# A change to a kernel

A Trainium2 kernel in Tile for eight cores. Each change is traced through the code before it is run; then its result is given, and at the end why.

## The inputs

From the reference program:

~~~python
kernel_name = 'mk_macaron_d1_jaxref_r8_0dc3fc'
~~~

The reference program's inputs, by name, type and shape, before any split over the cores:

~~~text
L0_attn_hidden_states: bfloat16 [16, 256, 128]
L0_attn_Wq: bfloat16 [128, 128]
L0_attn_Wk: bfloat16 [128, 128]
L0_attn_Wv: bfloat16 [128, 128]
L0_attn_Wo: bfloat16 [128, 128]
L0_ffn_gate_w: bfloat16 [8, 128]
L0_ffn_expert_bias: bfloat16 [8]
L0_ffn_w1: bfloat16 [8, 128, 352]
L0_ffn_w2: bfloat16 [8, 352, 128]
L0_ffn_w3: bfloat16 [8, 128, 352]
~~~

## The kernel

This version passes the check below.

~~~python
import numpy as np
import concourse.tile as tile
import concourse.bass as bass
from concourse import mybir
from concourse.masks import make_identity
from concourse.libnrt import PhysicalAddress, logical_to_physical_core_id
from concourse.kernels.custom_comms.operand import get_peer_info
BF = mybir.dt.bfloat16
F32 = mybir.dt.float32
I32 = mybir.dt.int32
ACTF = mybir.ActivationFunctionType
ALU = mybir.AluOpType
AX = mybir.AxisListType
ET = mybir.EngineType
NE, D, HID = 8, 128, 352
KC = (128, 128, 96)
EPS = 1e-5
LNEXP = "natural_log_exp_and_others"
def input_shard_spec():
    return {"L0_attn_hidden_states": (("core_a", "core_b", "hbm"), None, None)}
def constants():
    t = np.zeros((128, 38), np.float32)
    for p in range(128):
        t[p, (p % 32) // 8] = 1.0
        t[p, 4:12] = np.arange(8) - 100
        t[p, 12:20] = 8.0 ** np.arange(8)
        t[p, 20] = p if p < 8 else 0
        for e in range(8):
            t[p, 21 + e] = 1.0 if p < e else (-100.0 if p == e else 0.0)
        t[p, 29] = 1.0
        if p < 8:
            t[p, 30 + p] = p
    return t
def drive(main, side, every=1):
    for _ in main:
        for _ in range(every):
            next(side, None)
    for _ in side:
        pass
def kernel(tc, ins, outs):
    nc = tc.nc
    x_d = ins["L0_attn_hidden_states"]
    out = outs[0]
    V, S, G, T = nc.vector, nc.scalar, nc.gpsimd, nc.tensor
    tab_d = nc.inline_tensor(constants(), name="ctab")
    with tc.sbuf_pool(name="const", bufs=1) as cp, tc.sbuf_pool(name="work", bufs=1) as wp, \
            tc.psum_pool(name="ps", bufs=1, reuse_waits="tile") as pp_, \
            tc.manual_schedule(engines={ET.PE, ET.DVE, ET.Activation}):
        nbufs = {"S": 4, "a": 1, "m": 1, "o": 1, "y": 1}
        turn = [0]
        def bank(shape, dt, tags):
            turn[0] += 1
            tag = tags[turn[0] % len(tags)]
            return pp_.tile(shape, dt, name="ps_" + tag, tag=tag, bufs=nbufs[tag])
        S.preload_act_table_set(LNEXP)
        xb = cp.tile([128, 4, D], BF, name="xb")
        nc.sync.dma_start(out=xb[:].rearrange("p (b c) d -> p b c d", b=2),
                          in_=x_d.rearrange("b (p c) d -> p b c d", c=2))
        gate = cp.tile([8, D], BF, name="gate")
        nc.scalar.dma_start(out=gate[:], in_=ins["L0_ffn_gate_w"][:, :])
        tab = cp.tile([128, 38], F32, name="tab")
        nc.scalar.dma_start(out=tab[:], in_=tab_d[:, :])
        bias = cp.tile([128, NE], BF, name="bias")
        nc.scalar.dma_start(out=bias[:], in_=ins["L0_ffn_expert_bias"].rearrange("(o e) -> o e", o=1).to_broadcast([128, NE]))
        w1 = cp.tile([128, NE, HID], BF, name="w1")
        w3 = cp.tile([128, NE, HID], BF, name="w3")
        w2 = cp.tile([128, NE, 3, D], BF, name="w2")
        for lo, hi_ in ((0, 4), (4, 8)):
            for t, nm in ((w1, "L0_ffn_w1"), (w3, "L0_ffn_w3")):
                nc.sync.dma_start(out=t[:, lo:hi_, :], in_=ins[nm][lo:hi_, :, :].rearrange("e d h -> d e h"))
            nc.sync.dma_start(out=w2[:, lo:hi_, 0:2, :],
                              in_=ins["L0_ffn_w2"][lo:hi_, 0:256, :].rearrange("e (p k) d -> p e k d", k=2))
            nc.sync.dma_start(out=w2[0:96, lo:hi_, 2, :],
                              in_=ins["L0_ffn_w2"][lo:hi_, 256:352, :].rearrange("e p d -> p e d"))
        wqkvo = cp.tile([128, 4, D], BF, name="wqkvo")
        for i, nm in enumerate(("Wq", "Wk", "Wv", "Wo")):
            nc.sync.dma_start(out=wqkvo[:, i, :], in_=ins["L0_attn_" + nm][:, :])
        ident = cp.tile([128, 128], BF, name="ident")
        make_identity(nc, ident[:])
        epst = cp.tile([128, 1], F32, name="epst")
        G.memset(epst[:], EPS)
        cb = cp.tile([128, 38], BF, name="cb")
        G.tensor_copy(cb[:], tab[:])
        hmask = tab[:, 0:4]
        iota = tab[:, 4:12]
        pow8 = tab[:, 12:20]
        ecol = cb[:, 20:21]
        tri = cb[:, 21:29]
        ones = cb[:, 29:30]
        ediag = cb[:, 30:38]
        zero = cp.tile([128, 512], BF, name="zero")
        G.memset(zero[:], 0.0)
        Pm = cp.tile([128, 8], BF, name="Pm")
        us = cp.tile([128, 1], BF, name="us")
        w8 = cp.tile([128, 1], BF, name="w8")
        sT = cp.tile([128, 512], BF, name="sT")
        for t in (Pm, us, w8, sT):
            G.memset(t[:], 0.0)
        vaug = [cp.tile([128, 2, 16, 9], BF, name="vaug%d" % b) for b in range(2)]
        for b in range(2):
            G.memset(vaug[b][:, :, :, 8:9], 1.0)
        gT = cp.tile([128, 2, NE], BF, name="gT")
        gW = cp.tile([128, 2, NE], BF, name="gW")
        x1T = [wp.tile([128, 512], BF, name="x1T%d" % b) for b in range(2)]
        wT = cp.tile([128, 4, D], BF, name="wT")
        hiT = wp.tile([128, 512], BF, name="hiT")
        hb = [wp.tile([128, 512], BF, name="hb%d" % k) for k in range(3)]
        xs = [wp.tile([128, 512], BF, name="xs%d" % i) for i in range(2)]
        ez = wp.tile([128, 4, NE], F32, name="ez")
        mk = wp.tile([128, 4, NE], BF, name="mk")
        wgt = wp.tile([128, 4, NE], BF, name="wgt")
        x1 = [wp.tile([128, 2, D], F32, name="x1_%d" % b) for b in range(2)]
        x2 = [wp.tile([128, 2, D], F32, name="x2_%d" % b) for b in range(2)]
        kT = [wp.tile([128, 256], BF, name="kT%d" % b) for b in range(2)]
        qm = [wp.tile([128, 4, 256], BF, name="qm%d" % b) for b in range(2)]
        mine = [wp.tile([128, 2, D], BF, name="mine%d" % b) for b in range(2)]
        every = [wp.tile([128, 8, 256], BF, name="every%d" % b) for b in range(2)]
        for b in range(2):
            G.memset(every[b][:], 0.0)
        ofin = [None, None]
        idle_bank = [None]
        def warm(n):
            for _ in range(n if idle_bank[0] is not None else 0):
                T.matmul(idle_bank[0][:], lhsT=ident[:], rhs=zero[:], start=True, stop=True, skip_group_check=True)
        def copy(eng):
            return S.copy if eng is S else eng.tensor_copy
        def rsqrt_act(var, n, tag):
            r = wp.tile([128, n], F32, name="rstd", tag=tag + "rs")
            S.activation(r[:], var, ACTF.Ln, bias=epst[:])
            S.activation(r[:], r[:], ACTF.Exp, scale=-0.5)
            return r
        def ln_stats(x, n, tag):
            st = wp.tile([128, n, 6], F32, name="st", tag=tag + "st")
            mv = wp.tile([128, n, 2], F32, name="mv", tag=tag + "mv")
            for c in range(n):
                V.bn_stats(st[:, c, :], x[:, c, :])
            for c in range(n):
                V.bn_aggr(mv[:, c, :], st[:, c, :])
            return mv
        def gate_prep(tags):
            gs = cp.tile([8, 1], F32, name="gs")
            V.tensor_reduce(gs[:], gate[:], axis=AX.X, op=ALU.add)
            V.tensor_scalar(gs[:], gs[:], 1.0 / D, None, op0=ALU.mult)
            gh = cp.tile([8, 2, D], BF, name="gh")
            V.tensor_scalar(gh[:, 0, :], gate[:], gs[:], None, op0=ALU.subtract)
            V.scalar_tensor_tensor(gh[:, 1, :], gate[:], gs[:], gh[:, 0, :], op0=ALU.subtract, op1=ALU.subtract)
            pg = bank([128, 2, NE], BF, tags)
            for i in range(2):
                T.transpose(pg[:, i, :], gh[:, i, :], ident[0:8, 0:8])
            V.tensor_copy(gT[:], pg[:])
        def bc(t, n):
            return t.unsqueeze(2).to_broadcast([128, n, NE])
        def transposes(srcs, dst, tags, ev):
            pt = bank([128, len(srcs) * 128], BF, tags)
            for i, s in enumerate(srcs):
                T.transpose(pt[:, i * 128:(i + 1) * 128], s, ident[:])
            warm(2)
            copy(ev)(dst, pt[:])
        def select(rstd, c0, n, key):
            cs = slice(c0, c0 + n)
            sm = wp.tile([128, n], F32, name="sm", tag=key + "sm")
            V.tensor_reduce(sm[:], ez[:, cs, :], axis=AX.X, op=ALU.add)
            sel = wp.tile([128, n, NE], F32, name="sel", tag=key + "sel")
            for c in range(n):
                V.scalar_tensor_tensor(sel[:, c, :], bias[:], sm[:, c:c + 1], ez[:, c0 + c, :], op0=ALU.mult, op1=ALU.add)
            top = wp.tile([128, n, 8], F32, name="top", tag=key + "top")
            for c in range(n):
                V.max(top[:, c, :], sel[:, c, :])
            V.tensor_tensor(mk[:, cs, :], sel[:], top[:, :, 1:2].to_broadcast([128, n, NE]), op=ALU.is_ge)
            rr = wp.tile([128, n], F32, name="rr", tag=key + "rr")
            V.reciprocal(rr[:], sm[:])
            V.tensor_tensor(rr[:], rr[:], rstd[:], op=ALU.mult)
            return rr
        def weigh(rr, c0, n):
            for c in range(n):
                V.scalar_tensor_tensor(wgt[:, c0 + c, :], ez[:, c0 + c, :], rr[:, c:c + 1], mk[:, c0 + c, :],
                                       op0=ALU.mult, op1=ALU.mult)
        def listing(rr, c0, n, key, tags, ev, res):
            pc = bank([8, 1], F32, tags)
            for c in range(4):
                T.matmul(pc[:], lhsT=mk[:, c, :], rhs=ones, start=c == 0, stop=c == 3)
            warm(1)
            V.tensor_scalar(us[0:8, :], pc[:], 0.5, None, op0=ALU.is_gt)
            weigh(rr, c0, n)
            px = bank([8, 1], F32, tags)
            T.matmul(px[:], lhsT=tri, rhs=us[:], start=True, stop=True)
            ps = bank([8, 512], BF, tags)
            for c in range(4):
                T.transpose(ps[:, c * 128:(c + 1) * 128], wgt[:, c, :], ident[:])
            warm(1)
            junk = wp.tile([8, 8], F32, name="junk", tag=key + "junk")
            with nc.allow_low_precision(reason="powers of eight"):
                V.scalar_tensor_tensor(junk[:], iota[0:8, :], px[:], pow8[0:8, :],
                                       op0=ALU.is_equal, op1=ALU.mult, accum_out=w8[0:8, :])
            V.tensor_scalar(Pm[0:8, :], iota[0:8, :], px[:], None, op0=ALU.is_equal)
            copy(ev)(sT[0:8, :], ps[:])
            pl = bank([1, 16], F32, tags)
            T.matmul(pl[:, 0:1], lhsT=w8[:], rhs=ecol, start=True, stop=True)
            warm(1)
            li = wp.tile([1, 1], I32, name="li", tag=key + "li")
            V.tensor_copy(li[:], pl[:, 0:1])
            res.append(li)
        def first_router(res, tags):
            xT = wp.tile([128, 512], BF, name="xT")
            transposes([xb[:, c, :] for c in range(4)], xT[:], tags, S)
            mv = ln_stats(xb, 4, "r1")
            gate_prep(tags)
            rstd = rsqrt_act(mv[:, :, 1], 4, "r1")
            lg = bank([128, 4, NE], F32, tags)
            for c in range(4):
                for j in range(2):
                    T.matmul(lg[:, c, :], lhsT=xT[:, c * 128:(c + 1) * 128], rhs=gT[:, j, :], start=j == 0, stop=j == 1)
            warm(4)
            m = wp.tile([128, 4], F32, name="m", tag="r1m")
            V.tensor_reduce(m[:], lg[:], axis=AX.X, op=ALU.max)
            z = wp.tile([128, 4, NE], F32, name="z", tag="r1z")
            V.tensor_tensor(z[:], lg[:], bc(m[:], 4), op=ALU.subtract)
            V.tensor_tensor(z[:], z[:], bc(rstd[:], 4), op=ALU.mult)
            hi = wp.tile([128, 4, D], BF, name="hi", tag="r1hi")
            for c in range(4):
                V.tensor_scalar(hi[:, c, :], xb[:, c, :], mv[:, c, 0:1], None, op0=ALU.subtract)
            S.activation(ez[:], z[:], ACTF.Exp)
            S.preload_act_table(ACTF.Silu)
            transposes([hi[:, c, :] for c in range(4)], hiT[:], tags, S)
            listing(select(rstd, 0, 4, "r1"), 0, 4, "r1", tags, S, res)
        def gate_parts(b, tags):
            xh = wp.tile([128, 2, D], BF, name="xh", tag="xh", bufs=2)
            xl = wp.tile([128, 2, D], BF, name="xl", tag="xl", bufs=2)
            G.tensor_copy(xh[:], x1[b][:])
            G.tensor_tensor(xl[:], x1[b][:], xh[:], op=ALU.subtract)
            yield
            transposes([xh[:, 0, :], xh[:, 1, :], xl[:, 0, :], xl[:, 1, :]], x1T[b][:], tags, V)
        def gate_through_wo(tags):
            pg = bank([128, NE], F32, tags)
            for j in range(2):
                T.matmul(pg[:], lhsT=wqkvo[:, 3, :], rhs=gT[:, j, :], start=j == 0, stop=j == 1)
            V.tensor_copy(gW[:, 0, :], pg[:])
            V.tensor_tensor(gW[:, 1, :], pg[:], gW[:, 0, :], op=ALU.subtract)
        def second(b, tags, ev, res, then_silu):
            key = "s%d" % b
            o = ofin[b]
            rl = wp.tile([128, 2, 16, 1], F32, name="rl", tag="rl", bufs=2)
            V.reciprocal(rl[:], o[:, :, :, 8:9])
            ao = wp.tile([128, 2, 16, 8], BF, name="ao", tag="ao", bufs=2)
            V.tensor_tensor(ao[:].rearrange("p a h d -> p (a h) d"), o[:].rearrange("p a h d -> p (a h) d")[:, :, 0:8],
                            rl[:].rearrange("p a h d -> p (a h) d").to_broadcast([128, 32, 8]), op=ALU.mult)
            yield
            aoT = wp.tile([128, 256], BF, name="aoT", tag="aoT", bufs=2)
            transposes([ao[:, sc, :, :].rearrange("p h d -> p (h d)") for sc in range(2)], aoT[:], tags, ev)
            yield
            py = bank([128, 2, D], F32, tags)
            for sc in range(2):
                T.matmul(py[:, sc, :], lhsT=aoT[:, sc * 128:(sc + 1) * 128], rhs=wT[:, 3, :], start=True, stop=True)
            lg = bank([128, 2, NE], F32, ["y"])
            for c in range(2):
                xh, xl, at = (t[:, o_ + c * 128:o_ + (c + 1) * 128] for t, o_ in ((x1T[b], 0), (x1T[b], 256), (aoT, 0)))
                terms = [(xh, gT, 0), (xh, gT, 1), (xl, gT, 0), (at, gW, 0), (at, gW, 1)]
                for i, (l, g, j) in enumerate(terms):
                    T.matmul(lg[:, c, :], lhsT=l, rhs=g[:, j, :], start=i == 0, stop=i == 4)
            warm(4)
            V.tensor_tensor(x2[b][:], py[:], x1[b][:], op=ALU.add)
            mv = ln_stats(x2[b], 2, key)
            yield
            rstd = rsqrt_act(mv[:, :, 1], 2, key)
            m = wp.tile([128, 2], F32, name="m", tag=key + "m")
            V.tensor_reduce(m[:], lg[:], axis=AX.X, op=ALU.max)
            z = wp.tile([128, 2, NE], F32, name="z", tag=key + "z")
            V.tensor_tensor(z[:], lg[:], bc(m[:], 2), op=ALU.subtract)
            hi = wp.tile([128, 2, D], BF, name="hi", tag=key + "hi")
            if then_silu:
                V.tensor_tensor(z[:], z[:], bc(rstd[:], 2), op=ALU.mult)
            for c in range(2):
                V.tensor_scalar(hi[:, c, :], x2[b][:, c, :], mv[:, c, 0:1], None, op0=ALU.subtract)
            if not then_silu:
                yield
                V.tensor_tensor(z[:], z[:], bc(rstd[:], 2), op=ALU.mult)
                yield
            S.activation(ez[:, 2 * b:2 * b + 2, :], z[:], ACTF.Exp)
            if then_silu:
                S.preload_act_table(ACTF.Silu)
            pt = bank([128, 256], BF, tags)
            for c in range(2):
                T.transpose(pt[:, c * 128:(c + 1) * 128], hi[:, c, :], ident[:])
            warm(4)
            yield
            rr = select(rstd, 2 * b, 2, key)
            if then_silu:
                copy(ev)(hiT[:, b * 256:(b + 1) * 256], pt[:])
                listing(rr, 2, 2, key, tags, S, res)
            else:
                yield
                copy(ev)(hiT[:, b * 256:(b + 1) * 256], pt[:])
                weigh(rr, 0, 2)
        why = "expert numbers and their count, made on chip from one-hot rows"
        def ffn(li, tags, yout):
            def scaled(i):
                sb = bank([128, 512], F32, tags)
                T.matmul(sb[:], lhsT=Pm[:, i:i + 1].to_broadcast([128, 128]), rhs=sT[:], start=True, stop=True)
                if i:
                    sc = wp.tile([128, 512], BF, name="sc", tag="sc", bufs=2)
                    S.copy(sc[:], sb[:])
                    return sc
                return sb
            def scale(i, sb):
                V.tensor_tensor(xs[i % 2][:], hiT[:], sb[:], op=ALU.mult)
            scale(0, scaled(0))
            W = nc.values_load(li[0:1, 0:1], engines=[ET.PE, ET.DVE, ET.Activation], min_val=0, max_val=8 ** 8 - 1,
                               skip_runtime_bounds_check_because=why)
            ids = [(W >> (3 * i)) & 7 for i in range(8)]
            y = bank([128, 4, D], F32, ["y"])
            yout.append(y)
            def mm2(e, k, first):
                M = KC[k]
                for c in range(4):
                    T.matmul(y[:, c, :], lhsT=hb[k][0:M, c * 128:(c + 1) * 128],
                             rhs=w2[0:M, bass.ds(e, 1), k, :].rearrange("p o d -> p (o d)"),
                             start=first and k == 0 and c == 0, stop=True, skip_group_check=True)
            def block(i):
                sb = None
                for k in range(3):
                    M = KC[k]
                    pair = tuple(bank([128, 512], F32, tags) for _ in range(2))
                    for dst, w in zip(pair, (w1, w3)):
                        wk = w[:, bass.ds(ids[i], 1), k:256:2] if k < 2 else w[:, bass.ds(ids[i], 1), 256:352]
                        T.matmul(dst[0:M, :], lhsT=wk.rearrange("p o d -> p (o d)"), rhs=xs[i % 2][:], start=True, stop=True)
                    sl = wp.tile([128, 512], BF, name="sl", tag="sl", bufs=3)
                    S.activation(sl[0:M, :], pair[0][0:M, :], ACTF.Silu)
                    if k == 0 and i < 7:
                        sb = scaled(i + 1)
                    if i > 0:
                        mm2(ids[i - 1], k, i == 1)
                    if k == 1 and i < 7:
                        scale(i + 1, sb)
                    V.tensor_tensor(hb[k][0:M, :], sl[0:M, :], pair[1][0:M, :], op=ALU.mult)
                    yield
            def deep(i):
                with tc.If(W > 8 ** i - 1, preferred_fallthrough_block=False) as c:
                    for _ in block(i):
                        pass
                    if i < 7:
                        deep(i + 1)
                    else:
                        for k in range(3):
                            mm2(ids[7], k, False)
                with c.Else():
                    for k in range(3):
                        mm2(ids[i - 1], k, False)
            yield
            yield from block(0)
            yield from block(1)
            yield from block(2)
            deep(3)
        def prep(b, y, tags, idle):
            V.scalar_tensor_tensor(x1[b][:], y[:, 2 * b:2 * b + 2, :], 0.5, xb[:, 2 * b:2 * b + 2, :], op0=ALU.mult, op1=ALU.add)
            mv = ln_stats(x1[b], 2, "at%d" % b)
            yield
            rstd = rsqrt_act(mv[:, :, 1], 2, "at%d" % b)
            yield
            xn = wp.tile([128, 2, D], BF, name="xn", tag="xn", bufs=2)
            for c in range(2):
                V.tensor_scalar(xn[:, c, :], x1[b][:, c, :], mv[:, c, 0:1], rstd[:, c:c + 1], op0=ALU.subtract, op1=ALU.mult)
            yield
            xnT = wp.tile([128, 256], BF, name="xnT", tag="xnT", bufs=2)
            transposes([xn[:, 0, :], xn[:, 1, :]], xnT[:], tags, S if idle else V)
            yield
            pq = bank([128, 256], F32, tags)
            pk = bank([128, 256], F32, tags)
            T.matmul(pq[:], lhsT=wT[:, 0, :], rhs=xnT[:], start=True, stop=True)
            T.matmul(pk[:], lhsT=wT[:, 1, :], rhs=xnT[:], start=True, stop=True)
            qT = wp.tile([128, 256], BF, name="qT", tag="qT", bufs=2)
            V.tensor_copy(qT[:], pq[:])
            copy(S if idle else V)(kT[b][:], pk[:])
            if not idle:
                yield
            for j in range(4):
                V.tensor_scalar(qm[b][:, j, :], qT[:], hmask[:, j:j + 1], None, op0=ALU.mult)
            yield
            pv = bank([128, 2, D], F32, tags)
            for c in range(2):
                T.matmul(pv[:, c, :], lhsT=xnT[:, c * 128:(c + 1) * 128], rhs=wT[:, 2, :], start=True, stop=True)
            V.tensor_copy(vaug[b][:, :, :, 0:8], pv[:].rearrange("p c (h d) -> p c h d", d=8))
        def attn():
            tiles = [(b, n, tci, gi) for b in range(2) for n in range(4) for tci in range(2) for gi in range(2)]
            sps, pts = {}, {}
            def score(t):
                b, n, tci, gi = tiles[t]
                g = n % 2 * 2 + gi
                r = slice(32 * g, 32 * g + 32)
                sps[t] = bank([128, 2, 256], F32, ["S"])
                T.matmul(sps[t][:], lhsT=kT[b][r, tci * 128: tci * 128 + 128],
                         rhs=qm[b][r, n // 2 * 2:n // 2 * 2 + 2, :], start=True, stop=True)
            def pv(b, n, q):
                gi, jj = q // 2, q % 2
                h = 4 * (n % 2 * 2 + gi) + 2 * (n // 2) + jj
                first = n == 0 and q == 0
                if first:
                    ofin[b] = bank([128, 2, 16, 9], F32, ["o"])
                o = ofin[b]
                for sc in range(2):
                    for tci in range(2):
                        T.matmul(o[:, sc, h, :], lhsT=pts[b, n, tci, gi][:, jj, sc * 128:(sc + 1) * 128],
                                 rhs=vaug[b][:, tci, h, :], start=first and sc == 0 and tci == 0,
                                 stop=tci == 1, skip_group_check=True)
            for t in range(4):
                score(t)
            yield
            for t in range(32):
                b, n, tci, gi = tiles[t]
                pe = wp.tile([128, 2, 256], BF, name="pe", tag="pe", bufs=12)
                S.activation(pe[:], sps[t][:], ACTF.Exp, scale=float(1 / np.sqrt(8)))
                pts[tiles[t]] = pe
                if t % 2:
                    for u in (t + 3, t + 4):
                        if u < 32:
                            score(u)
                    if t % 16 >= 4:
                        for u in (t - 5, t - 4):
                            pv(u // 16, u % 16 // 4, u % 4)
                if t == 15 or t == 31:
                    for u in range(t - 3, t + 1):
                        pv(b, 3, u % 4)
                yield
        def chain(*gens):
            for g in gens:
                yield from g
        def step(g, n=1):
            for _ in range(n):
                next(g, None)
        wide = ["S", "S", "S", "S", "a", "m", "o"]
        busy = ["m", "a"]
        r1 = []
        idle_bank[0] = bank([128, 512], F32, ["y"])
        warm(2)
        first_router(r1, ["m", "o", "S"])
        idle_bank[0] = None
        ys = []
        f0 = ffn(r1[0], wide, ys)
        step(f0, 7)
        pw = bank([128, 512], BF, ["o"])
        for i in range(4):
            T.transpose(pw[:, i * 128:(i + 1) * 128], wqkvo[:, i, :], ident[:])
        S.copy(wT[:], pw[:])
        gate_through_wo(["m"])
        step(f0, 99)
        S.preload_act_table_set(LNEXP)
        at = attn()
        p0 = prep(0, ys[0], ["m", "o", "a"], True)
        p1 = chain(prep(1, ys[0], busy, False), gate_parts(1, busy))
        g0 = gate_parts(0, busy)
        r2 = []
        step(p0, 3)
        step(p1)
        step(p0, 2)
        step(at)
        step(p0, 9)
        step(at, 3)
        step(p1)
        step(at, 2)
        step(g0)
        for _ in range(6):
            step(p1)
            step(at, 1)
        step(g0)
        step(p1, 9)
        step(at, 5)
        s0 = second(0, busy, V, r2, False)
        for n in (2, 1, 3, 1, 1, 1, 2, 1, 1, 1):
            step(s0)
            step(at, n)
        ys, ys2 = [], []
        step(at, 99)
        step(s0, 99)
        idle_bank[0] = bank([128, 512], F32, ["S"])
        warm(2)
        s1 = second(1, ["m", "o", "a"], V, r2, True)
        step(s1, 99)
        idle_bank[0] = None
        f1 = ffn(r2[0], wide, ys2)
        step(f1, 99)
        for b in range(2):
            V.scalar_tensor_tensor(mine[b][:], ys2[0][:, 2 * b:2 * b + 2, :], 0.5, x2[b][:], op0=ALU.mult, op1=ALU.add)
        ov = out.rearrange("(r b) (p c) d -> b r p c d", b=2, c=2)
        with tc.collective(replica_groups=[list(range(8))], shared_outs=[e[:] for e in every], sems=2) as cc:
            for arm in tc.SwitchCoreId([ET.Pool]):
                me = arm.logical % 8
                first = arm.logical - me
                chip = [PhysicalAddress.from_phys(logical_to_physical_core_id(first + r, arm.node_id_4),
                                                  node_id=arm.node_id_4) for r in range(8)]
                to = get_peer_info(chip[me], chip[0])
                for b in range(2):
                    cc.remote_dma(every[b][:, me, :], mine[b][:].rearrange("p c d -> p (c d)"), remote_sem=cc.sems[b],
                                  pid=chip[0].pnc, routing_id=chip[0].rid, dma_engine_mask=to.peer_dma_mask)
                if me == 0:
                    n = sum(bin(get_peer_info(c, chip[0]).peer_dma_mask).count("1") for c in chip)
                    for b in range(2):
                        cc.wait_inc(cc.sems[b], n, acquire=[every[b][:]])
        for b in range(2):
            ev_ = every[b][:].rearrange("p r (c d) -> p r c d", c=2)
            for h, eng in enumerate((nc.sync, S)):
                eng.dma_start(out=ov[b, 4 * h:4 * h + 4].rearrange("r p c d -> p r (c d)"),
                              in_=ev_[:, 4 * h:4 * h + 4].rearrange("p r c d -> p r (c d)"))
~~~

## The check

Each version is built for the chip and then run in the instruction-level simulator with its race detector on. The run must end, and the outputs must be finite and agree with the reference within bounds. A version can fail by a data race, a semaphore race, a deadlock, NaN or inf, wrong values, a read of memory that it has not written, or a refusal by the build. The simulator fills memory that was never written with NaN and refuses most reads of bytes that still belong to an earlier tile. Tile gives a tile its slot at its first write; tiles of one tag take their slots in the order in which the code first writes them, while other ready work may be reordered; a deadlock over slots is found when the kernel is built.

## Change 1, to the kernel above

~~~diff
--- before.py
+++ after.py
@@ -15,11 +15,12 @@
 NE, D, HID = 8, 128, 352
 KC = (128, 128, 96)
 EPS = 1e-5
+LIMIT = 255.0 * 2 ** 16
 LNEXP = "natural_log_exp_and_others"
 def input_shard_spec():
     return {"L0_attn_hidden_states": (("core_a", "core_b", "hbm"), None, None)}
 def constants():
-    t = np.zeros((128, 38), np.float32)
+    t = np.zeros((128, 39), np.float32)
     for p in range(128):
         t[p, (p % 32) // 8] = 1.0
         t[p, 4:12] = np.arange(8) - 100
@@ -28,6 +29,7 @@
         for e in range(8):
             t[p, 21 + e] = 1.0 if p < e else (-100.0 if p == e else 0.0)
         t[p, 29] = 1.0
+        t[p, 38] = -LIMIT
         if p < 8:
             t[p, 30 + p] = p
     return t
@@ -58,7 +60,7 @@
                           in_=x_d.rearrange("b (p c) d -> p b c d", c=2))
         gate = cp.tile([8, D], BF, name="gate")
         nc.scalar.dma_start(out=gate[:], in_=ins["L0_ffn_gate_w"][:, :])
-        tab = cp.tile([128, 38], F32, name="tab")
+        tab = cp.tile([128, 39], F32, name="tab")
         nc.scalar.dma_start(out=tab[:], in_=tab_d[:, :])
         bias = cp.tile([128, NE], BF, name="bias")
         nc.scalar.dma_start(out=bias[:], in_=ins["L0_ffn_expert_bias"].rearrange("(o e) -> o e", o=1).to_broadcast([128, NE]))
@@ -79,7 +81,7 @@
         make_identity(nc, ident[:])
         epst = cp.tile([128, 1], F32, name="epst")
         G.memset(epst[:], EPS)
-        cb = cp.tile([128, 38], BF, name="cb")
+        cb = cp.tile([128, 39], BF, name="cb")
         G.tensor_copy(cb[:], tab[:])
         hmask = tab[:, 0:4]
         iota = tab[:, 4:12]
@@ -88,6 +90,7 @@
         tri = cb[:, 21:29]
         ones = cb[:, 29:30]
         ediag = cb[:, 30:38]
+        huge = cb[:, 38:39]
         zero = cp.tile([128, 512], BF, name="zero")
         G.memset(zero[:], 0.0)
         Pm = cp.tile([128, 8], BF, name="Pm")
@@ -118,6 +121,7 @@
         for b in range(2):
             G.memset(every[b][:], 0.0)
         ofin = [None, None]
+        unsafe = [None, None]
         idle_bank = [None]
         def warm(n):
             for _ in range(n if idle_bank[0] is not None else 0):
@@ -194,11 +198,17 @@
                                        op0=ALU.is_equal, op1=ALU.mult, accum_out=w8[0:8, :])
             V.tensor_scalar(Pm[0:8, :], iota[0:8, :], px[:], None, op0=ALU.is_equal)
             copy(ev)(sT[0:8, :], ps[:])
-            pl = bank([1, 16], F32, tags)
-            T.matmul(pl[:, 0:1], lhsT=w8[:], rhs=ecol, start=True, stop=True)
+            pl = bank([1, 65], F32, tags)
+            for b in range(2 if unsafe[0] is not None else 0):
+                T.matmul(pl[:, 32 * b + 1:32 * b + 33], lhsT=huge, rhs=unsafe[b][:], start=b == 0, stop=True,
+                         skip_group_check=True)
+            T.matmul(pl[:, 0:1], lhsT=w8[:], rhs=ecol, start=unsafe[0] is None, stop=True, skip_group_check=True)
             warm(1)
             li = wp.tile([1, 1], I32, name="li", tag=key + "li")
-            V.tensor_copy(li[:], pl[:, 0:1])
+            if unsafe[0] is None:
+                V.tensor_copy(li[:], pl[:, 0:1])
+            else:
+                V.tensor_reduce(li[:], pl[:], axis=AX.X, op=ALU.max)
             res.append(li)
         def first_router(res, tags):
             xT = wp.tile([128, 512], BF, name="xT")
@@ -236,11 +246,17 @@
                 T.matmul(pg[:], lhsT=wqkvo[:, 3, :], rhs=gT[:, j, :], start=j == 0, stop=j == 1)
             V.tensor_copy(gW[:, 0, :], pg[:])
             V.tensor_tensor(gW[:, 1, :], pg[:], gW[:, 0, :], op=ALU.subtract)
-        def second(b, tags, ev, res, then_silu):
+        def second(b, tags, ev, res, then_silu, guard=True):
             key = "s%d" % b
             o = ofin[b]
             rl = wp.tile([128, 2, 16, 1], F32, name="rl", tag="rl", bufs=2)
             V.reciprocal(rl[:], o[:, :, :, 8:9])
+            if guard:
+                cl = wp.tile([128, 2, 16, 1], F32, name="cl", tag="cl")
+                G.tensor_scalar(cl[:], rl[:], 1e-30, 1e20, op0=ALU.max, op1=ALU.min)
+                G.tensor_tensor(cl[:], cl[:], rl[:], op=ALU.subtract)
+                unsafe[b] = wp.tile([128, 32], BF, name="unsafe%d" % b)
+                G.tensor_scalar(unsafe[b][:], cl[:].rearrange("p a h d -> p (a h d)"), 0.0, 1.0, op0=ALU.is_equal, op1=ALU.subtract)
             ao = wp.tile([128, 2, 16, 8], BF, name="ao", tag="ao", bufs=2)
             V.tensor_tensor(ao[:].rearrange("p a h d -> p (a h) d"), o[:].rearrange("p a h d -> p (a h) d")[:, :, 0:8],
                             rl[:].rearrange("p a h d -> p (a h) d").to_broadcast([128, 32, 8]), op=ALU.mult)
@@ -251,7 +267,7 @@
             py = bank([128, 2, D], F32, tags)
             for sc in range(2):
                 T.matmul(py[:, sc, :], lhsT=aoT[:, sc * 128:(sc + 1) * 128], rhs=wT[:, 3, :], start=True, stop=True)
-            lg = bank([128, 2, NE], F32, ["y"])
+            lg = bank([128, 2, NE], F32, ["y" if guard else "S"])
             for c in range(2):
                 xh, xl, at = (t[:, o_ + c * 128:o_ + (c + 1) * 128] for t, o_ in ((x1T[b], 0), (x1T[b], 256), (aoT, 0)))
                 terms = [(xh, gT, 0), (xh, gT, 1), (xl, gT, 0), (at, gW, 0), (at, gW, 1)]
@@ -292,10 +308,11 @@
                 copy(ev)(hiT[:, b * 256:(b + 1) * 256], pt[:])
                 weigh(rr, 0, 2)
         why = "expert numbers and their count, made on chip from one-hot rows"
-        def ffn(li, tags, yout):
+        def ffn(li, tags, yout, otherwise=None):
+            pick = Pm if li is not None else ident
             def scaled(i):
                 sb = bank([128, 512], F32, tags)
-                T.matmul(sb[:], lhsT=Pm[:, i:i + 1].to_broadcast([128, 128]), rhs=sT[:], start=True, stop=True)
+                T.matmul(sb[:], lhsT=pick[:, i:i + 1].to_broadcast([128, 128]), rhs=sT[:], start=True, stop=True)
                 if i:
                     sc = wp.tile([128, 512], BF, name="sc", tag="sc", bufs=2)
                     S.copy(sc[:], sb[:])
@@ -304,11 +321,14 @@
             def scale(i, sb):
                 V.tensor_tensor(xs[i % 2][:], hiT[:], sb[:], op=ALU.mult)
             scale(0, scaled(0))
-            W = nc.values_load(li[0:1, 0:1], engines=[ET.PE, ET.DVE, ET.Activation], min_val=0, max_val=8 ** 8 - 1,
-                               skip_runtime_bounds_check_because=why)
-            ids = [(W >> (3 * i)) & 7 for i in range(8)]
-            y = bank([128, 4, D], F32, ["y"])
-            yout.append(y)
+            if li is not None:
+                W = nc.values_load(li[0:1, 0:1], engines=[ET.PE, ET.DVE, ET.Activation], min_val=0, max_val=2 ** 31 - 1,
+                                   skip_runtime_bounds_check_because=why)
+                ids = [(W >> (3 * i)) & 7 for i in range(8)]
+                yout.append(bank([128, 4, D], F32, ["y"]))
+            else:
+                ids = list(range(8))
+            y = yout[0]
             def mm2(e, k, first):
                 M = KC[k]
                 for c in range(4):
@@ -342,6 +362,9 @@
                     else:
                         for k in range(3):
                             mm2(ids[7], k, False)
+                        if otherwise is not None:
+                            with tc.If(W > int(LIMIT) - 1, preferred_fallthrough_block=False):
+                                otherwise()
                 with c.Else():
                     for k in range(3):
                         mm2(ids[i - 1], k, False)
@@ -349,7 +372,13 @@
             yield from block(0)
             yield from block(1)
             yield from block(2)
-            deep(3)
+            if li is not None:
+                deep(3)
+            else:
+                for i in range(3, 8):
+                    yield from block(i)
+                for k in range(3):
+                    mm2(7, k, False)
         def prep(b, y, tags, idle):
             V.scalar_tensor_tensor(x1[b][:], y[:, 2 * b:2 * b + 2, :], 0.5, xb[:, 2 * b:2 * b + 2, :], op0=ALU.mult, op1=ALU.add)
             mv = ln_stats(x1[b], 2, "at%d" % b)
@@ -420,6 +449,28 @@
                     for u in range(t - 3, t + 1):
                         pv(b, 3, u % 4)
                 yield
+        def attn_with_max(b):
+            ofin[b] = o = bank([128, 2, 16, 9], F32, ["o"])
+            first = True
+            for g in range(4):
+                r = slice(32 * g, 32 * g + 32)
+                for j in range(4):
+                    for sc in range(2):
+                        ss = slice(sc * 128, sc * 128 + 128)
+                        s_ = bank([128, 256], F32, ["S"])
+                        T.matmul(s_[:], lhsT=qm[b][r, j, ss], rhs=kT[b][r, :], start=True, stop=True)
+                        top = wp.tile([128, 1], F32, name="rowmax", tag="rowmax", bufs=2)
+                        V.tensor_reduce(top[:], s_[:], axis=AX.X, op=ALU.max)
+                        V.tensor_scalar(top[:], top[:], -float(1 / np.sqrt(8)), None, op0=ALU.mult)
+                        p_ = wp.tile([128, 256], BF, name="prow", tag="prow", bufs=2)
+                        S.activation(p_[:], s_[:], ACTF.Exp, scale=float(1 / np.sqrt(8)), bias=top[:])
+                        pT = wp.tile([128, 256], BF, name="pT", tag="pT", bufs=2)
+                        transposes([p_[:, 0:128], p_[:, 128:256]], pT[:], ["m", "a"], V)
+                        for tci in range(2):
+                            T.matmul(o[:, sc, 4 * g + j, :], lhsT=pT[:, tci * 128:(tci + 1) * 128],
+                                     rhs=vaug[b][:, tci, 4 * g + j, :], start=first, stop=tci == 1,
+                                     skip_group_check=True)
+                            first = False
         def chain(*gens):
             for g in gens:
                 yield from g
@@ -475,11 +526,21 @@
         s1 = second(1, ["m", "o", "a"], V, r2, True)
         step(s1, 99)
         idle_bank[0] = None
-        f1 = ffn(r2[0], wide, ys2)
+        def from_attention():
+            S.preload_act_table_set(LNEXP)
+            for b in range(2):
+                attn_with_max(b)
+                for _ in second(b, ["m", "a"], V, [], b == 1, False):
+                    pass
+            for _ in ffn(None, wide, ys2):
+                pass
+        f1 = ffn(r2[0], wide, ys2, from_attention)
         step(f1, 99)
         for b in range(2):
             V.scalar_tensor_tensor(mine[b][:], ys2[0][:, 2 * b:2 * b + 2, :], 0.5, x2[b][:], op0=ALU.mult, op1=ALU.add)
         ov = out.rearrange("(r b) (p c) d -> b r p c d", b=2, c=2)
+        for b in range(2):
+            (nc.sync, S)[b].dma_start(out=ov[b, 0], in_=mine[b][:])
         with tc.collective(replica_groups=[list(range(8))], shared_outs=[e[:] for e in every], sems=2) as cc:
             for arm in tc.SwitchCoreId([ET.Pool]):
                 me = arm.logical % 8
@@ -487,15 +548,17 @@
                 chip = [PhysicalAddress.from_phys(logical_to_physical_core_id(first + r, arm.node_id_4),
                                                   node_id=arm.node_id_4) for r in range(8)]
                 to = get_peer_info(chip[me], chip[0])
-                for b in range(2):
+                for b in range(2 if me else 0):
                     cc.remote_dma(every[b][:, me, :], mine[b][:].rearrange("p c d -> p (c d)"), remote_sem=cc.sems[b],
                                   pid=chip[0].pnc, routing_id=chip[0].rid, dma_engine_mask=to.peer_dma_mask)
                 if me == 0:
-                    n = sum(bin(get_peer_info(c, chip[0]).peer_dma_mask).count("1") for c in chip)
+                    cc.wait_entry_barrier(synchronizes=[])
+                    n = sum(bin(get_peer_info(c, chip[0]).peer_dma_mask).count("1") for c in chip[1:])
                     for b in range(2):
                         cc.wait_inc(cc.sems[b], n, acquire=[every[b][:]])
         for b in range(2):
             ev_ = every[b][:].rearrange("p r (c d) -> p r c d", c=2)
             for h, eng in enumerate((nc.sync, S)):
-                eng.dma_start(out=ov[b, 4 * h:4 * h + 4].rearrange("r p c d -> p r (c d)"),
-                              in_=ev_[:, 4 * h:4 * h + 4].rearrange("p r c d -> p r (c d)"))
+                lo, hi_ = ((1, 4), (4, 8))[h]
+                eng.dma_start(out=ov[b, lo:hi_].rearrange("r p c d -> p r (c d)"),
+                              in_=ev_[:, lo:hi_].rearrange("p r c d -> p r (c d)"))
~~~

### Trace

1. Hunks in order.
 - `LIMIT` = 255·65536 = 16711680; the constant table grows to 39 columns, with column 38 = `-LIMIT`; `tab` and `cb` follow, and `huge` is a new view.
 - `unsafe` list added.
 - `listing`: `pl` is [1,65] (260 B, one bank), with two more matmuls and a max reduce into `li`.
 - `second`: Pool ops on `rl` make `cl` and `unsafe[b]`; `lg` uses tag "S" when unguarded.
 - `ffn`: `li` may be None, `max_val` rises, and an inner `tc.If` calls `otherwise`.
 - `attn_with_max`: tags "o", "S", "m", "a"; new SBUF tags rowmax, prow, pT.
 - `from_attention` is passed to `f1`.
 - Tail: `mine` goes directly to `ov[b, 0]`, core 0 sends nothing, an explicit entry barrier is added, `n` sums over `chip[1:]`, and the last stores start at rank 1.

2. Is `-LIMIT` exact in `cb`, which is BF? 255 takes eight significant bits and the rest is a power of two, so bf16 holds it. `G.tensor_copy(cb[:], tab[:])` writes all 39 columns after the DMA of `tab`, whose shape matches `constants()`.

3. The flag. For an ordinary sum, `rl` lies within 1e-30..1e20, so max then min return `rl`, the subtract gives 0, and `is_equal` then minus 1 gives 0. For an infinity the difference is not 0, giving -1; NaN compares unequal, also -1. `cl` and `rl` are SBUF tiles, so Pool touches no PSUM. Where a Pool op reads `cl`, it reads partitions its own cores wrote, and the shape is [128,32] throughout. `unsafe0` and `unsafe1` are separately named, like `x1_0` and `x1_1`. The single `cl` slot passes from b=0 to b=1 after its last Pool read. No hazard here.

4. Accumulation in `pl`. With guards set: b=0 writes columns 1–32 with `start=True`, b=1 writes 33–64 with `start=False`, and column 0 is written with `start=False`. Does column 0 add to stale data? The Trainium skill's PSUM page says a `first_mm` matmul clears the bits of the whole 2 KiB bank in the written quadrants, so the two later writes find clear bits and overwrite. The columns are disjoint: 1+32+32 = 65, every column the reduce reads is written. `warm(1)` goes to the idle bank, a different "S" slot held at that time; `pl` comes from "m", "o" or "a". In the first call `unsafe[0]` is None, so `start` is True and only column 0 is copied out.

5. Does `listing` ever run with only one flag set? `second(0, ..., False)` ends in `weigh` and never calls it; `second(1, ..., True)` sets `unsafe[1]` first. Both exist.

6. Values of W. The normal largest list is all eight experts ascending, octal 76543210 = 16434824, below 16711680, so the inner test `W > int(LIMIT) - 1` is false. A flagged column gives n·LIMIT, n ≤ 128: at most 2139095040, below 2^31, and exact in fp32. Then W exceeds 8^7-1, so every `deep` test is taken and `& 7` keeps each id in 0..7. No out-of-bounds index on either path. The reduce is a maximum, not an accumulation, with a 4-byte SBUF output, so the conversion loses nothing. How the builder treats an int32 reduce output is not printed.

7. The rare block must build even if not executed. Banks: S 4 plus a, m, o, y = 8. `attn_with_max(0)` takes "o"; scores rotate through "S"; transposes use "m"/"a". `second(0, ["m","a"])` reads o. The turn counter gives aoT parity p, py 1-p, lg on "S", then hi's `pt` 1-p again; py has been read by the x2 add earlier in the order. In `listing`, px and ps take consecutive turns, so different tags; `pl` reuses px's, after `Pm` has read it. `attn_with_max(1)` takes "o" after the two reads of `o` in `second(0)`. No slot cycle. Does `lg` take the live `y`? The changed tag `"S"` prevents exactly that, since `ys2[0]` still holds "y".

8. Shapes in that block: `qm[b][r, j, ss]` is [32,128] and `kT[b][r, :]` is [32,256], both starting at partition 32g; scores are [query, key]. `transposes` puts keys on partitions, and each 128-column half multiplies `vaug` for head 4g+j. The old formula 4(n%2·2+gi)+2(n//2)+jj is the same head. `o` is 288 fp32 = 1152 B. `first` clears the bank once, before the disjoint columns; the second tci accumulates. `bias=top[:]` is [128,1] fp32.

9. `ffn(None, wide, ys2)`: `yout[0]` is the bank from the outer call. `pick` is `ident`, so column i selects row i of `sT`, whose rows 0–7 are weights by expert. `block(0)` multiplies nothing into y; `block(1)` calls `mm2(0, 0, True)`, restarting the bank; a middle trip `block(4)` adds expert 3; after `block(7)`, `mm2(7, k, False)` adds the last. `S.preload_act_table_set(LNEXP)` precedes the Exp/Ln use, and `second(1)` reloads Silu. `idle_bank[0]` is None, so `warm` issues nothing. The inner `second` skips Pool work, leaving PE, DVE and Activation, the engines holding W.

10. Slots inside the block: `rl` with two buffers gets a third and a fourth tile, whose slots' earlier occupants were also read by Pool. Those reads precede `unsafe`, which PE consumed before `li`, so they finish; no instruction inside the block is needed by them. New SBUF per partition: cl 128, unsafe 128, rowmax 8 plus padding, prow and pT 2048 bytes together; the weights are about 17 KiB, far from the limit.

11. Direct store: `mine[b]` [128,2,128] into `ov[b, 0]`, p c d, the same shape; the dtype matches what `every` stored. The later stores cover ranks 1:4 and 4:8, disjoint from rank 0. Nonzero cores now store their own rows at rank 0; previously they stored their zeroed `every`, so the passing result already cannot rest on those cores' copies.

12. Semaphores. Does `n` still match? Senders are `me` = 1..7, each issuing one DMA per b with the mask towards `chip[0]`, and the sum runs over `chip[1:]`. Core 0's share is missing on both sides. `every[b][:, 0, :]` no longer receives rank 0 but the stores start at 1; it was memset. Could a peer's write pass core 0's memset? Peers' `cc.remote_dma` keep their position, and `cc.wait_entry_barrier(synchronizes=[])` makes core 0, having no send, take its barrier wait explicitly. The internals of that barrier are not printed; the Trainium skill does not say.

13. Weighing: no line traced gives a fault. The riskiest access is the arrival of peers' rows and semaphores at core 0, closed as far as printed by `cc.wait_inc` with the matching `chip[1:]` count; next is the [1,65] reduce, closed by the bank clear at b=0. The remaining doubt lies in build rules for the large conditional block. The forecast is a pass.

Verdict before the run: it passes the check (chance of passing: 77 in 100).

### Result

The version passed the check.

## Why change 1 passed

A near version deadlocked:

~~~text
concourse.bass_interp.DeadlockException: Deadlock detected!
Tile ps_y_1968 (needed by I-1969, InstMatmult from kernel.py::275) is waiting for a slot of tag 'y' of pool 'ps' (bufs=1); all of that tag's slots are held by ps_y_1200.
If the tiles on a line above must be live at the same time, raise bufs= for their tag or give some of them another tag.
Core 0, ins I-1970, InstMatmult from kernel.py::275 deadlocked waiting for instruction I-1969, InstMatmult from kernel.py::275 to start in instruction I-1970
Core 0, ins I-1971, InstMatmult from kernel.py::275 deadlocked waiting for instruction I-1970, InstMatmult from kernel.py::275 to start in instruction I-1971
[cut]
~~~

From that version to this one:

~~~diff
--- before.py
+++ after.py
@@ -268,5 +268,5 @@
             for sc in range(2):
                 T.matmul(py[:, sc, :], lhsT=aoT[:, sc * 128:(sc + 1) * 128], rhs=wT[:, 3, :], start=True, stop=True)
-            lg = bank([128, 2, NE], F32, ["y"])
+            lg = bank([128, 2, NE], F32, ["y" if guard else "S"])
             for c in range(2):
                 xh, xl, at = (t[:, o_ + c * 128:o_ + (c + 1) * 128] for t, o_ in ((x1T[b], 0), (x1T[b], 256), (aoT, 0)))
@@ -553,4 +553,5 @@
                                   pid=chip[0].pnc, routing_id=chip[0].rid, dma_engine_mask=to.peer_dma_mask)
                 if me == 0:
+                    cc.wait_entry_barrier(synchronizes=[])
                     n = sum(bin(get_peer_info(c, chip[0]).peer_dma_mask).count("1") for c in chip[1:])
                     for b in range(2):
~~~

The place most likely to break was the rescue call `second(b, ["m", "a"], V, [], b == 1, False)`, built inside `deep` while the feed-forward's `y` is still live. Tag "y" has one slot (`nbufs` gives `"y": 1`). That bank was appended to `yout`; the rescue `ffn(None, wide, ys2)` takes it again with `y = yout[0]`, and `mine[b]` reads `ys2[0]` after the join. So its release lies behind the rescue block, and a second "y" tile inside that block could never get the slot.

`lg = bank([128, 2, NE], F32, ["y" if guard else "S"])` sends the unguarded `lg` to "S", which has four slots whose score tiles have already been read. The guarded calls keep "y", which is free then: `prep` has read the first feed-forward's y, and `ys2[0]` is first written later.

The near version kept `["y"]`; it also lacked `cc.wait_entry_barrier(synchronizes=[])`, on which its message says nothing. The message says `ps_y_1968`, needed by I-1969, waits for tag 'y' with bufs=1, all held by `ps_y_1200`. It places I-1969 at line 275, which, counted on from the hunk header, is the matmul into `lg`. The last "y" tile that the code writes before the rescue's `lg` is `ys2[0]`, so that is the holder.

The rule is the message's own: tiles live together need more `bufs` or different tags. That deadlock was found in building, so it gave no program.

On a chip. No chip run of this version is shown, and a pass in the simulator leaves that open.

The trace in hindsight. The forecast was right. Step 7 decided it: it asked whether `lg` takes the live `y` and closed that with the "S" tag, the very point the near version broke on. Step 13 left this tag out of its riskiest places, naming the peers' arrival and the reduce instead.

Step 3 is false in "the shape is [128,32] throughout": `cl` and `rl` are [128,2,16,1], and only the last Pool op's input view and output are [128,32].

Recounted and right: 16434824, 2139095040, 1152 B, 65 columns, 17 KiB.

Step 12 rested on the unprinted barrier, and step 6 left the int32 reduce output open. The result settles both in the build and simulator for this run; whether the rescue branch executed there is not shown.

To carry over. When a helper is called again inside a branch, list every tile it allocates by tag and check that no one-slot tag is still held by a tile read after that branch.
